# A change to a kernel

A Trainium2 kernel in raw Bass. Each change is traced through the code before it is run; then its result is given, and at the end why.

## The inputs

From the reference program:

~~~python
kernel_name = 'mk_flamingo_gated_d1_seqx_r8_4ef6cb'
~~~

The reference program's inputs, by name, type and shape:

~~~text
x: float32 [32, 128, 128]
ctx_1024: float32 [32, 120, 128]
mask_Bx1x1xS2_ik0: int32 [32, 1, 1, 120]
g_xattn: float32 [1]
g_ffn: float32 [1]
L0_xattn_Wq: float32 [128, 128]
L0_xattn_bq: float32 [128]
L0_xattn_Wk: float32 [128, 128]
L0_xattn_bk: float32 [128]
L0_xattn_Wv: float32 [128, 128]
L0_xattn_bv: float32 [128]
L0_ffn_w_up: float32 [512, 128]
L0_ffn_w_down: float32 [128, 512]
~~~

## The kernel

This version passes the check below. Parts that the changes do not touch are left out, as marked.

~~~python
from contextlib import ExitStack
import concourse.bass as bass
from concourse import mybir
F32 = mybir.dt.float32
F32R = mybir.dt.float32r
BF16 = mybir.dt.bfloat16
I32 = mybir.dt.int32
ALU = mybir.AluOpType
ACT = mybir.ActivationFunctionType
AX = mybir.AxisListType
B, S, D = 32, 128, 128
KV = 120
H, HD = 16, 8
F = 512
NB = 4
QUADS = B // NB
G, J = 4, 4
C = 4
FC = F // 128
FS = 3
LN_EPS = 1e-5
RMS_EPS = 1e-8
SCALE = float(HD) ** -0.5
VC = 32
NT = 3 * G + 1
def flamingo_kernel(nc, x, context, mask, g_xattn, g_ffn, wq, bq, wk, bk, wv, bv, w_up, w_down, out):
    ctx = ExitStack()
    with ctx:
        def sb(name, shape, dt=F32):
            return ctx.enter_context(nc.sbuf_tensor(name, shape, dt))
        def psum(name, shape):
            return ctx.enter_context(nc.psum_tensor(name, shape, F32))
        def sem(name):
            return ctx.enter_context(nc.semaphore(name))
# ... lines 35 to 37 left out
        ones = sb("ones", [128, 128])
# ... lines 39 to 99 left out
        wd_t = sb("wd_t", [128, FC, D], F32R)
        y = sb("y", [S, NB, D])
        y_hi, y_lo = q_hi, q_lo
        act_h = [v[:].rearrange("p b h c -> p (b h c)").rearrange("p (c n) -> p c n", c=FC) for v in v_store]
        squares = p_store[:].rearrange("p g j s -> p g (j s)")
        h_hi = [r[:, 0:FS, :] for r in q_rows]
        h_lo = [k[:].rearrange("p g j b k -> p (g j b k)")[:, 0:FS * NB * S].rearrange("p (c n) -> p c n", c=FS)
                for k in k_slots]
        ffn_t = sb("ffn_t", [D, NB * S])
        square_sum = sb("square_sum", [128, 2, NB * S])
        gelu_warm = sb("gelu_warm", [128, 1])
        mean_sq = sb("mean_sq", [S, NB])
        rms = sb("rms", [S, NB])
        rms_inv = sb("rms_inv", [S, NB])
        out_scale = sb("out_scale", [S, NB])
        ps_s = [psum(f"ps_s{i}", [128, 512]) for i in range(2)]
        ps_st = [psum(f"ps_st{i}", [128, 512]) for i in range(2)]
        ps_o = psum("ps_o", [128, 512])
        ps_t = psum("ps_t", [128, 512])
        ps_p = [psum(f"ps_p{i}", [128, 512]) for i in range(2)]
# ... lines 120 to 183 left out
        stats2_ok = sem("stats2_ok")
# ... lines 185 to 188 left out
        scale2_ok = sem("scale2_ok")
# ... lines 190 to 197 left out
        yt_ps = sem("yt_ps")
        yhi_ok = sem("yhi_ok")
        ylo_ok = sem("ylo_ok")
        hhi_ok = sem("hhi_ok")
        hlo_ok = sem("hlo_ok")
        ft_ok = sem("ft_ok")
        back_ps = sem("back_ps")
        up_ps = sem("up_ps")
        gelu_ok = sem("gelu_ok")
        sq_ok = sem("sq_ok")
        sqsum_ok = sem("sqsum_ok")
        down_ps = sem("down_ps")
        ssq_ps = sem("ssq_ps")
        meansq_ok = sem("meansq_ok")
        rms_ok = sem("rms_ok")
        rmse_ok = sem("rmse_ok")
        rinv_ok = sem("rinv_ok")
        oscale_ok = sem("oscale_ok")
        res_ok = sem("res_ok")
        st_out = sem("st_out")
        EXP0, O0, X20 = 2, 1, 1
        GELU0, SUM0, FT0, RES0 = FC, 1, 1, 1
        up_banks = ps_s + ps_st
        EARLY, LATE = slice(0, B + 1 - 2 * NB), slice(B + 1 - 2 * NB, B + 1)
        block = ctx.enter_context(nc.Block())
        def quads(eng, step):
            with eng.Fori(0, QUADS // 2 - 1) as it:
                for par in range(2):
                    step(it, par, 2)
            step(QUADS // 2 - 1, 0, 1)
            step(QUADS // 2 - 1, 1, 0)
        @block.sync
        def _(sp):
            def load_x(q, par):
                sp.dma_start(xs[:, bass.ds(q * NB + 1, NB), :], x[bass.ds(q * NB, NB)].rearrange("b s d -> s b d")) \
                    .then_inc(ld_x[par], 16)
            sp.dma_start(mask_rows[:], mask).then_inc(ld_masks, 16)
            load_x(0, 0)
            sp.dma_start(context_in[:, 0], context[0:NB].rearrange("b k d -> k b d")).then_inc(ld_ctx[0], 16)
            sp.dma_start(mask_in[:], mask[0:NB].rearrange("b k -> (b k)").rearrange("(o n) -> o n", o=1)
                         .to_broadcast([KV, NB * KV])).then_inc(ld_mask, 16)
# ... lines 239 to 243 left out
            def load_context(q, par):
                sp.dma_start(context_in[:, par], context[bass.ds(q * NB, NB)].rearrange("b k d -> k b d")) \
                    .then_inc(ld_ctx[par], 16)
            def load_mask(q):
                sp.dma_start(mask_in[:], mask[bass.ds(q * NB, NB)].rearrange("b k -> (b k)")
                             .rearrange("(o n) -> o n", o=1).to_broadcast([KV, NB * KV])).then_inc(ld_mask, 16)
# ... lines 250 to 258 left out
            def spread(rows, width, slots, done, half):
                n = NB // 2 * width
                for j in range(J):
                    sp.dma_start(slots[half][32 * j:32 * j + 32, :, j].rearrange("p g b s -> p g (b s)").bitcast(F32),
                                 rows[32 * j:32 * j + 32, :, half * n:(half + 1) * n].bitcast(F32)) \
                        .then_inc(done[half], 16)
            def spread_quad(q, par, first=False):
                if first:
                    sp.wait_ge(pad_ok, 2)
# ... lines 268 to 280 left out
            spread_quad(0, 0, first=True)
            def step(k, par, ahead):
                q = 2 * k + par
                if ahead == 2:
                    sp.wait_ge(invalid_ok, q + 2)
                    load_mask(q + 2)
                    sp.wait_ge(ct_ps, q + 1)
                    load_context(q + 2, par)
                    load_x(q + 2, par)
                if ahead:
                    spread_quad(q + 1, 1 - par)
            quads(sp, step)
            with sp.Fori(0, QUADS) as q:
                sp.wait_ge(res_ok, RES0 + NB * (q + 1))
                sp.dma_start(out[bass.ds(q * NB, NB)].rearrange("b s d -> s b d"),
                             xs[:, bass.ds(q * NB + 1, NB), :]).then_inc(st_out, 16)
            sp.wait_ge(st_out, 16 * QUADS)
        @block.gpsimd
        def _(pool):
            pool.memset(ident[:], 0.0).then_inc(ident_zero, 1)
            pool.wait_ge(ident_zero, 1)
            pool.affine_select(out=ident[:], in_=ident[:], compare_op=ALU.not_equal, fill=1.0, base=0,
                               pattern=[[-1, 128]], channel_multiplier=1).then_inc(ident_ok, 1)
            pool.memset(ones[:], 1.0).then_inc(ones_ok, 1)
            pool.memset(minus_half[:], -0.5).then_inc(power_ok, 1)
            pool.memset(half[:], 0.5).then_inc(power_ok, 1)
            def diagonals(q):
                pool.wait_ge(fill_ok, NB * q + 1)
                for b in range(NB):
                    pool.tensor_tensor(diag[:, b, :], ident[0:KV, 0:KV],
                                       valid[:, bass.ds(q * NB + b, 1)].to_broadcast([KV, KV]), ALU.mult) \
                        .then_inc(diag_ok, 1)
            def deviations(q):
                pool.wait_ge(vareps_ok, q + 1)
                pool.tensor_tensor(rstd[:], var_eps[:], minus_half[:, 0:NB], ALU.pow).then_inc(rstd_ok, 1)
            def add_bias(q):
                pool.wait_ge(xn_ok, NB * (q + 1))
                pool.tensor_tensor(xs[:, bass.ds(q * NB + 1, NB), :], xs[:, bass.ds(q * NB + 1, NB), :],
                                   gated_bias[:].rearrange("p (o n) -> p o n", o=1).to_broadcast([S, NB, D]),
                                   ALU.add).then_inc(xb_ok, 1)
            pool.wait_ge(valid_ok, 1)
            diagonals(0)
# ... lines 323 to 325 left out
            diagonals(1)
            pool.memset(q_slots[0][:].bitcast(F32), 0.0).then_inc(pad_ok, 1)
            deviations(1)
            pool.memset(k_slots[1][:].bitcast(F32), 0.0).then_inc(pad_ok, 1)
            pool.memset(q_slots[1][:].bitcast(F32), 0.0).then_inc(pad_ok, 1)
            pool.memset(v_blocks[1], 0.0).then_inc(vzero_ok, 1)
            pool.wait_ge(gbias_ok, 1)
            add_bias(0)
            add_bias(1)
            def roots(n, cols):
                pool.wait_ge(moments2_ok, 5 * n + 4)
                pool.tensor_tensor(root[:, cols], var2[:, cols], half[:, cols], ALU.pow).then_inc(root_ok, 1)
                pool.wait_ge(moments2_ok, 5 * n + 5)
                pool.tensor_tensor(root_eps[:, cols], var2_eps[:, cols], half[:, cols], ALU.pow) \
                    .then_inc(root_ok, 1)
            def step(k, par, ahead):
                if ahead == 1:
                    roots(0, EARLY)
                if ahead == 2:
                    q = 2 * k + par + 2
                    diagonals(q)
                    deviations(q)
                    add_bias(q)
            quads(pool, step)
            roots(1, LATE)
            def low_parts(q, par):
                for c in range(FS):
                    pool.wait_ge(hhi_ok, FS * q + c + 1)
                    pool.tensor_tensor(h_lo[par][:, c, :], act_h[par][:, c, :], h_hi[par][:, c, :].bitcast(F32),
                                       ALU.subtract).then_inc(hlo_ok, 1)
            low_parts(0, 0)
            def stage(k, par, ahead):
                q = 2 * k + par
                if ahead:
                    low_parts(q + 1, 1 - par)
                pool.wait_ge(meansq_ok, q + 1)
                pool.tensor_tensor(rms[:], mean_sq[:], half[:, 0:NB], ALU.pow).then_inc(rms_ok, 1)
            quads(pool, stage)
        @block.scalar
        def _(act):
            act.wait_ge(ld_gates, 32)
            act.activation(tanh_g[:], gates[:], ACT.Tanh).then_inc(tanh_ok, 1)
            for n in range(3):
                act.wait_ge(wt_ps, n + 1)
                if n < 2:
                    act.activation(w_t[:, n, :], ps_s[n % 2][:, 0:D], ACT.Copy).then_inc(wt_ok, 1)
                else:
                    act.wait_ge(tanh_ok, 1)
                    act.activation(w_t[:, n, :], ps_s[n % 2][:, 0:D], ACT.Copy, scale=tanh_g[:, 0:1]) \
                        .then_inc(wt_ok, 1)
            def evacuate(task, q, par):
                bank = ps_p[task % 2]
                if task == 0:
                    act.wait_ge(xt_ps, q + 1)
                    act.activation(xn_t[:], bank[:], ACT.Copy).then_inc(xt_ok, 1)
                elif task == 1:
                    act.wait_ge(ct_ps, q + 1)
                    act.activation(context_t[:].rearrange("p b k -> p (b k)"), bank[:, 0:NB * KV], ACT.Copy) \
                        .then_inc(ct_ok, 1)
                elif task == 2:
                    act.wait_ge(q_ps, q + 1)
                    act.activation(q_hi[:], bank[:], ACT.Identity, bias=q_bias[:, 0:1]).then_inc(qhi_ok, 1)
                elif task == 3:
                    act.wait_ge(k_ps, q + 1)
                    act.activation(k_hi[:], bank[:, 0:NB * KV], ACT.Identity, bias=k_bias[:, 0:1]) \
                        .then_inc(khi_ok, 1)
                elif task > 8:
                    g = task - 9
                    act.wait_ge(qrows_ps, G * q + g + 1)
                    act.activation(q_rows[par][:, g, :], bank[:], ACT.Copy).then_inc(qrows_ok, 1)
                elif task > 4:
                    g = task - 5
                    act.wait_ge(krows_ps, G * q + g + 1)
                    act.activation(k_rows[par][:, g].rearrange("p b k -> p (b k)"), bank[:, 0:NB * KV], ACT.Copy) \
                        .then_inc(krows_ok, 1)
# ... lines 401 to 403 left out
            for n, dst in enumerate((wu_t[:], wd_t[:].rearrange("p c d -> p (c d)"))):
                act.wait_ge(ternt_ps, n + 1)
                act.activation(dst, ps_st[n][:], ACT.Copy).then_inc(ternt_ok, 1)
            act.activation(att_t[:], ident[:, 0:1].to_broadcast([128, 2 * S]).rearrange("p (a b) -> p a b", a=2),
                           ACT.Identity, bias=1.0, scale=0.0).then_inc(o_ok, O0)
            def high_part(q):
                act.wait_ge(yt_ps, q + 1)
                act.activation(y_hi[:], ps_p[0][:], ACT.Copy).then_inc(yhi_ok, 1)
            def step(k, par, ahead):
                q = 2 * k + par
                for b in range(NB):
                    t = NB * q + b
                    if ahead == 0 and b == 3:
                        high_part(0)
                    for g in range(G):
                        act.wait_ge(st_ps, G * t + g + 1)
                        act.activation(probs[:, g].rearrange("p j s -> p (j s)"), ps_st[g % 2][0:KV, :], ACT.Exp,
                                       scale=SCALE).then_inc(exp_ok, 1)
                        if ahead and b < 3:
                            evacuate(G * b + g, q + 1, 1 - par)
                    if ahead and b == 2:
                        evacuate(NT - 1, q + 1, 1 - par)
                    if ahead == 0 and b == 3:
                        act.activation(gelu_warm[:], tanh_g[:, 0:1], ACT.Gelu)
                    act.wait_ge(o_ps, t + 1)
                    act.activation(att_t[:].rearrange("p a s -> p (a s)"), ps_o[:, 0:2 * S], ACT.Copy) \
                        .then_inc(o_ok, 1)
            quads(act, step)
            def gelus(q, par):
                for c in range(FC):
                    act.wait_ge(up_ps, FC * q + c + 1)
                    act.activation(act_h[par][:, c, :], up_banks[c][:], ACT.Gelu).then_inc(gelu_ok, 1)
            def square(q, par):
                act.wait_ge(sqsum_ok, SUM0 + q)
                for c in range(FC):
                    act.wait_ge(gelu_ok, GELU0 + FC * q + c + 1)
                    act.activation(squares[:, c, :], act_h[par][:, c, :], ACT.Square).then_inc(sq_ok, 1)
            gelus(0, 0)
            high_part(1)
            square(0, 0)
            def stage(k, par, ahead):
                q = 2 * k + par
                if ahead:
                    gelus(q + 1, 1 - par)
                act.wait_ge(down_ps, q + 1)
                act.activation(ffn_t[:], ps_o[:], ACT.Copy).then_inc(ft_ok, 1)
                if ahead == 2:
                    high_part(q + 2)
                if ahead:
                    square(q + 1, 1 - par)
            quads(act, stage)
        @block.tensor
        def _(pe):
            pe.wait_ge(ident_ok, 1)
            pe.wait_ge(maskf_ok, 1)
            pe.transpose(ps_o[0:KV, 0:B], mask_rows_f[:], ident[0:B, 0:B]).then_inc(maskt_ps, 1)
            pe.wait_ge(valid_ok, 1)
            pe.wait_ge(ones_ok, 1)
            pe.matmul(ps_t[0:KV, 0:B], ones[0:KV, 0:KV], valid[:], start=True, stop=True).then_inc(count_ps, 1)
            pe.wait_ge(ld_w, 48)
            for n in range(3):
                if n == 2:
                    pe.wait_ge(wt_ok, 1)
                pe.transpose(ps_s[n % 2][:, 0:D], w_raw[:, n, :], ident[:]).then_inc(wt_ps, 1)
            def prepare(task, k, par, first=False):
                q = 2 * k + par
                bank = ps_p[task % 2]
                if task == 0:
# ... lines 472 to 474 left out
                    for b in range(NB):
                        mm = pe.transpose(bank[:, b * S:(b + 1) * S], xn[:, b, :], ident[:])
                    mm.then_inc(xt_ps, 1)
                elif task == 1:
                    pe.wait_ge(fill_ok, NB * (q + 1) + 1)
                    pe.wait_ge(ld_ctx[par], 16 * (k + 1))
                    for b in range(NB):
                        mm = pe.matmul(bank[:, b * KV:(b + 1) * KV], context_in[:, par, b, :], fill[:, b, :],
                                       start=True, stop=True)
                    mm.then_inc(ct_ps, 1)
                elif task == 2:
                    if first:
                        pe.wait_ge(wt_ok, 3)
                    pe.wait_ge(xt_ok, q + 1)
                    pe.matmul(bank[:], w_t[:, 0, :], xn_t[:], start=True, stop=True).then_inc(q_ps, 1)
                elif task == 3:
                    pe.wait_ge(ct_ok, q + 1)
                    pe.matmul(bank[:, 0:NB * KV], w_t[:, 1, :], context_t[:].rearrange("p b k -> p (b k)"),
                              start=True, stop=True).then_inc(k_ps, 1)
                elif task == 4:
                    pe.wait_ge(qlo_ok, q + 1)
                    for b in range(NB):
                        mm = pe.matmul(bank[0:KV, b * D:(b + 1) * D], context_t[:, b, :], w_t[:, 2, :],
                                       start=True, stop=True)
                    mm.then_inc(v_ps, 1)
                elif task < 9:
                    g = task - 5
# ... lines 502 to 521 left out
            def scores(t, b, par, g, first=False):
                if g >= 2 or not first:
                    pe.wait_ge(max_ok, G * t + g - 1)
                pe.matmul(ps_s[g % 2][:, 0:J * KV], q_rows[par][:, g, b * S:(b + 1) * S],
                          k_slots[b // 2][:, g, :, b % 2, :], start=True, stop=True).then_inc(s_ps, 1)
            def shifted(t, b, par, g):
                pe.wait_ge(exp_ok, EXP0 + G * t + g - 1)
                pe.wait_ge(max_ok, G * t + g + 1)
                bank = ps_st[g % 2][0:KV, :]
                pe.matmul(bank, k_rows[par][:, g, b, :], q_slots[b // 2][:, g, :, b % 2, :], start=True, stop=False)
                for j in range(J):
                    mm = pe.matmul(bank[:, j * S:(j + 1) * S],
                                   neg_max[:, b % 2, J * g + j:J * g + j + 1].to_broadcast([S, KV]),
                                   ident_b[:], start=False, stop=(j == J - 1))
                mm.then_inc(st_ps, 1)
            def products(t, q, b, par, g):
                pe.wait_ge(exp_ok, EXP0 + G * t + g + 1)
                if g == 0:
                    pe.wait_ge(o_ok, O0 + t)
                    if b == 0:
                        pe.wait_ge(v_ok, (G + 2) * (q + 1))
                half_of = slice(0, S) if g < 3 else slice(S, 2 * S)
                for j in range(J):
                    mm = pe.matmul(ps_o[32 * j:32 * j + 32, half_of], v_blocks[par][:, b, J * g + j, :],
                                   probs[:, g, j, :], start=(g in (0, 3)), stop=(g in (2, 3)))
                if g == 3:
                    mm.then_inc(o_ps, 1)
            def turn_back(t):
                pe.wait_ge(o_ok, O0 + t)
                pe.wait_ge(x2_ok, X20 + t)
                for n in range(2):
                    mm = pe.transpose(ps_t[:, n * S:(n + 1) * S], att_t[:, n, :], ident[:])
                mm.then_inc(t_ps, 1)
            for task in range(NT):
                prepare(task, 0, 0, first=True)
            pe.wait_ge(abs_ok, 2)
            pe.matmul(ps_o[:, 0:2], ones[:], abs_sum[:], start=True, stop=True).then_inc(abs_ps, 1)
            pe.wait_ge(qrows_ok, G)
            pe.wait_ge(kslots_ok[0], 16 * J)
# ... lines 561 to 563 left out
            for n in range(2):
                for c in range(FC):
                    mm = pe.transpose(ps_st[n][:, c * 128:(c + 1) * 128], tern[:, n, c * 128:(c + 1) * 128], ident[:])
                mm.then_inc(ternt_ps, 1)
            for g in range(2, G):
                scores(0, 0, 0, g)
# ... lines 570 to 572 left out
            def turn_y(q):
                pe.wait_ge(y_ok, NB * (q + 1))
                for b in range(NB):
                    mm = pe.transpose(ps_p[0][:, b * S:(b + 1) * S], y[:, b, :], ident[:])
                mm.then_inc(yt_ps, 1)
            def step(k, par, ahead):
                q = 2 * k + par
                for b in range(NB):
                    t = NB * q + b
                    if ahead == 0 and b == 3:
                        turn_y(0)
                    if b % 2 == 0:
                        pe.wait_ge(qslots_ok[b // 2], 16 * J * (q + 1))
                    for g in range(G):
                        shifted(t, b, par, g)
                        if g:
                            products(t, q, b, par, g - 1)
                        if g == 1:
                            turn_back(t)
                        if b < 3:
                            if b == 1 and g == 0:
                                pe.wait_ge(kslots_ok[1], 16 * J * (q + 1))
                            scores(t + 1, b + 1, par, g)
                        elif ahead:
                            if g == 0:
                                pe.wait_ge(qrows_ok, G * (q + 2))
                                pe.wait_ge(kslots_ok[0], 16 * J * (q + 2))
                            scores(t + 1, 0, 1 - par, g)
                        if ahead and b < 3:
                            prepare(G * b + g, k + par, 1 - par)
                    if ahead and b == 2:
                        prepare(NT - 1, k + par, 1 - par)
                    products(t, q, b, par, 3)
            quads(pe, step)
            def up(q):
                pe.wait_ge(yhi_ok, q + 1)
                pe.wait_ge(ylo_ok, q + 1)
                for c in range(FC):
                    w = wu_t[:, c * 128:(c + 1) * 128]
                    pe.wait_ge(gelu_ok, FC * q + c + 1)
                    pe.matmul(up_banks[c][:], w, y_hi[:], start=True, stop=False)
                    pe.matmul(up_banks[c][:], w, y_lo[:], start=False, stop=True).then_inc(up_ps, 1)
            def down(q, par):
                pe.wait_ge(ft_ok, FT0 + q)
                for c in range(FS, FC):
                    pe.wait_ge(gelu_ok, GELU0 + FC * q + c + 1)
                    pe.matmul(ps_o[:], wd_t[:, c, :].bitcast(F32), act_h[par][:, c, :], start=(c == FS), stop=False)
                pe.wait_ge(sqsum_ok, SUM0 + q + 1)
                for b in range(NB):
                    for n in range(2):
                        mm = pe.matmul(ps_p[1][:, b:b + 1], square_sum[:, n, b * S:(b + 1) * S], ones[:, 0:1],
                                       start=(n == 0), stop=(n == 1))
                    if b == NB - 1:
                        mm.then_inc(ssq_ps, 1)
                    if b < FS:
                        pe.wait_ge(hhi_ok, FS * q + b + 1)
                        pe.matmul(ps_o[:], wd_t[:, b, :], h_hi[par][:, b, :], start=False, stop=False)
                        pe.wait_ge(hlo_ok, FS * q + b + 1)
                        mm = pe.matmul(ps_o[:], wd_t[:, b, :], h_lo[par][:, b, :], start=False, stop=(b == FS - 1))
                    if b == FS - 1:
                        mm.then_inc(down_ps, 1)
            def turn_out(q):
                pe.wait_ge(ft_ok, FT0 + q + 1)
                pe.wait_ge(res_ok, RES0 + NB * q)
                for b in range(NB):
                    mm = pe.transpose(ps_t[:, b * D:(b + 1) * D], ffn_t[:, b * S:(b + 1) * S], ident[:])
                mm.then_inc(back_ps, 1)
            up(0)
            turn_back(B)
            turn_y(1)
            def stage(k, par, ahead):
                q = 2 * k + par
                if ahead:
                    up(q + 1)
                down(q, par)
                if ahead == 2:
                    turn_y(q + 2)
                turn_out(q)
            quads(pe, stage)
        @block.vector
        def _(dve):
            dve.wait_ge(ld_masks, 16)
            dve.tensor_copy(mask_rows_f[:], mask_rows[:]).then_inc(maskf_ok, 1)
            def ahead_of(k, par, piece, q_before=True):
                q = 2 * k + par
                if piece == 0:
                    dve.wait_ge(ld_mask, 16 * (q + 1))
# ... lines 660 to 665 left out
                elif piece in (2, 3):
# ... lines 667 to 671 left out
                    for b in range(2 * piece - 4, 2 * piece - 2):
                        dve.wait_ge(diag_ok, NB * q + b + 1)
                        dve.scalar_tensor_tensor(out=fill[:, b, :], in0=invalid[:, b, :],
                                                 scalar=valid_share[:, bass.ds(q * NB + b, 1)], in1=diag[:, b, :],
                                                 op0=ALU.mult, op1=ALU.add).then_inc(fill_ok, 1)
                elif piece == 4:
                    for b in range(NB):
                        dve.bn_aggr(moments[:, b, :], stats[:, b, :]).then_inc(moments_ok, 1)
                    dve.wait_ge(moments_ok, NB * (q + 1))
                    dve.tensor_scalar(var_eps[:], moments[:, :, 1], LN_EPS, None, ALU.add).then_inc(vareps_ok, 1)
                else:
                    dve.wait_ge(rstd_ok, q + 1)
                    for b in range(2 * piece - 10, 2 * piece - 8):
                        dve.tensor_scalar(xn[:, b, :], xs[:, q * NB + b + 1, :], moments[:, b, 0:1],
                                          rstd[:, b:b + 1], ALU.subtract, ALU.mult).then_inc(xn_ok, 1)
            piece_at = {(1, 2): 0, (1, 3): 1, (2, 1): 2, (2, 2): 3, (2, 3): 4, (3, 1): 5, (3, 3): 6}
            def evacuate(task, q, par):
                bank = ps_p[task % 2]
                if task == 2:
                    dve.wait_ge(qhi_ok, q + 1)
                    dve.scalar_tensor_tensor(out=q_lo[:], in0=bank[:], scalar=q_bias[:, 0:1],
                                             in1=q_hi[:].bitcast(F32), op0=ALU.add, op1=ALU.subtract) \
                        .then_inc(qlo_ok, 1)
                elif task == 3:
                    dve.wait_ge(khi_ok, q + 1)
                    dve.scalar_tensor_tensor(out=k_lo[:], in0=bank[:, 0:NB * KV], scalar=k_bias[:, 0:1],
                                             in1=k_hi[:].bitcast(F32), op0=ALU.add, op1=ALU.subtract) \
                        .then_inc(klo_ok, 1)
                elif task == 4:
                    dve.wait_ge(v_ps, q + 1)
                    dve.wait_ge(vzero_ok, par + 1)
                    keep = valid[:, bass.ds(q * NB, NB)]
                    for g in range(G):
                        dve.tensor_tensor(v_store[par][0:KV, :, J * g:J * g + J, (g % 3) * HD:(g % 3 + 1) * HD],
                                          bank[0:KV].rearrange("p (b g j i) -> p b g j i", b=NB, g=G, j=J)[:, :, g],
                                          keep.rearrange("p (b o n) -> p b o n", o=1, n=1).to_broadcast([KV, NB, J, HD]),
                                          ALU.mult).then_inc(v_ok, 1)
                    dve.tensor_copy(bass.AP(v_store[par], 24, [[NB * H * VC, KV], [H * VC, NB], [J * VC + 1, 3], [VC, J]]),
                                    keep.rearrange("p (b o n) -> p b o n", o=1, n=1).to_broadcast([KV, NB, 3, J])) \
                        .then_inc(v_ok, 1)
                    dve.tensor_copy(v_blocks[par][:, :, 12:16, 24],
                                    keep.rearrange("p (b o) -> p b o", o=1).to_broadcast([KV, NB, J])) \
                        .then_inc(v_ok, 1)
            def maximum(t, b, g):
                dve.wait_ge(s_ps, G * t + g + 1)
                dve.tensor_reduce(neg_max[:, b % 2, J * g:J * g + J],
                                  ps_s[g % 2][:, 0:J * KV].rearrange("p (j k) -> p j k", j=J),
                                  AX.X, ALU.max, negate=True).then_inc(max_ok, 1)
            def finish(t):
                tb = ps_t[:]
                dve.wait_ge(t_ps, t + 1)
                first = tb[:, 0:128].rearrange("p (j c) -> p j c", j=J)
                second = tb[:, 128:256].rearrange("p (j c) -> p j c", j=J)
                dve.reciprocal(inv_den[:, 0:12].rearrange("p (a j) -> p a j", a=3),
                               first[:, :, 24:27].rearrange("p j a -> p a j")).then_inc(den_ok, 1)
                dve.reciprocal(inv_den[:, 12:16], second[:, :, 24]).then_inc(den_ok, 1)
                dve.wait_ge(den_ok, 2 * t + 1)
                dve.tensor_tensor(att[:, 0:96].rearrange("p (a j i) -> p a j i", a=3, j=J),
                                  first[:, :, 0:24].rearrange("p j (a i) -> p a j i", a=3),
                                  inv_den[:, 0:12].rearrange("p (a j o) -> p a j o", a=3, o=1)
                                  .to_broadcast([S, 3, J, HD]), ALU.mult).then_inc(att_ok, 1)
                dve.wait_ge(den_ok, 2 * t + 2)
                dve.tensor_tensor(att[:, 96:128].rearrange("p (j i) -> p j i", j=J), second[:, :, 0:HD],
                                  inv_den[:, 12:16].rearrange("p (j o) -> p j o", o=1).to_broadcast([S, J, HD]),
                                  ALU.mult).then_inc(att_ok, 1)
                dve.wait_ge(att_ok, 2 * t + 2)
                dve.tensor_tensor(xs[:, t, :], xs[:, t, :], att[:], ALU.add).then_inc(x2_ok, 1)
            def measure(t):
                dve.bn_stats(stats2[:, t], xs[:, t, :]).then_inc(stats2_ok, 1)
            dve.wait_ge(maskt_ps, 1)
            dve.tensor_scalar(valid[:], ps_o[0:KV, 0:B], 0.0, None, ALU.not_equal).then_inc(valid_ok, 1)
            dve.memset(var2[:], 0.0).then_inc(fill_ok, 1)
            ahead_of(0, 0, 1)
            dve.wait_ge(count_ps, 1)
            dve.tensor_scalar(valid_n[:], ps_t[0:KV, 0:B], 1.0, None, ALU.max).then_inc(count_ok, 1)
            dve.wait_ge(stats_ok, NB)
            ahead_of(0, 0, 4)
# ... lines 749 to 751 left out
            dve.wait_ge(valid_ok, 1)
            dve.tensor_tensor(valid_share[:], valid_share[:], valid[:], ALU.mult).then_inc(share_ok, 1)
            ahead_of(0, 0, 0)
            ahead_of(0, 0, 5)
# ... lines 756 to 764 left out
            for n, cs in parts.items():
                for c in cs:
                    last = dve.tensor_copy(
                        select[n][:].rearrange("p g (j c i) -> p g j c i", j=J, c=C)[:, :, :, c, :],
                        ident[:].rearrange("p (g j i) -> p g j i", g=G, j=J))
            last.then_inc(sel_ok, 1)
            dve.memset(v_blocks[0], 0.0).then_inc(vzero_ok, 1)
            evacuate(2, 0, 0)
# ... lines 773 to 775 left out
            dve.wait_ge(ld_bias, 48)
            dve.tensor_scalar(gated_bias[:], v_bias[:], tanh_g[:, 0:1], None, ALU.mult).then_inc(gbias_ok, 1)
            dve.tensor_copy(ident_b[:], ident[:]).then_inc(ident_b_ok, 1)
            for piece in range(5):
# ... lines 780 to 787 left out
            dve.wait_ge(abs_ps, 1)
            dve.tensor_scalar(thresh[:], ps_o[:, 0:2], 1.0 / (F * D), 0.5, ALU.mult, ALU.mult).then_inc(thresh_ok, 1)
            dve.tensor_scalar(neg_thresh[:], ps_o[:, 0:2], 1.0 / (F * D), -0.5, ALU.mult, ALU.mult) \
                .then_inc(thresh_ok, 1)
            dve.wait_ge(thresh_ok, 2)
            for n in range(2):
                dve.tensor_scalar(tern_neg[:, n, :], raws[n], neg_thresh[:, n:n + 1], None, ALU.is_lt).then_inc(neg_ok, 1)
            for n in range(2):
                dve.wait_ge(neg_ok, n + 1)
                dve.scalar_tensor_tensor(out=tern[:, n, :], in0=raws[n], scalar=thresh[:, n:n + 1],
                                         in1=tern_neg[:, n, :], op0=ALU.is_gt, op1=ALU.subtract) \
                    .then_inc(tern_ok, 1)
            dve.memset(xs[:, 0, :], 0.0).then_inc(x2_ok, X20)
            dve.memset(inv_den[:], 0.0).then_inc(exp_ok, EXP0)
            dve.memset(out_scale[:], 0.0).then_inc(gelu_ok, GELU0)
            for g in range(G):
                maximum(0, 0, g)
            dve.wait_ge(x2_ok, X20)
            def moments_of(n, cols):
                even, odd = stats2[:, cols, 0], stats2[:, cols, 1]
                dve.tensor_tensor(mean2[:, cols], even[:, :, 1], odd[:, :, 1], ALU.add).then_inc(moments2_ok, 1)
                dve.tensor_tensor(mean_gap[:, cols], even[:, :, 1], odd[:, :, 1], ALU.subtract).then_inc(moments2_ok, 1)
                dve.tensor_tensor(var2[:, cols], even[:, :, 2], odd[:, :, 2], ALU.add).then_inc(moments2_ok, 1)
                dve.wait_ge(moments2_ok, 5 * n + 3)
                dve.tensor_scalar(mean2[:, cols], mean2[:, cols], 0.5, None, ALU.mult).then_inc(gap_ok, 1)
                dve.scalar_tensor_tensor(out=mean_gap[:, cols], in0=mean_gap[:, cols], scalar=0.25,
                                         in1=mean_gap[:, cols], op0=ALU.mult, op1=ALU.mult).then_inc(gap_ok, 1)
                dve.wait_ge(gap_ok, 2 * n + 2)
                dve.scalar_tensor_tensor(out=var2[:, cols], in0=var2[:, cols], scalar=1.0 / D, in1=mean_gap[:, cols],
                                         op0=ALU.mult, op1=ALU.add).then_inc(moments2_ok, 1)
                dve.wait_ge(moments2_ok, 5 * n + 4)
                dve.tensor_scalar(var2_eps[:, cols], var2[:, cols], LN_EPS, None, ALU.add).then_inc(moments2_ok, 1)
            def scales_of(n, cols):
                dve.wait_ge(root_ok, 2 * n + 2)
                dve.scalar_tensor_tensor(out=ffn_den[:, cols], in0=root_eps[:, cols], scalar=RMS_EPS,
                                         in1=root[:, cols], op0=ALU.mult, op1=ALU.add).then_inc(den2_ok, 1)
                dve.wait_ge(den2_ok, n + 1)
                dve.reciprocal(ffn_scale[:, cols], ffn_den[:, cols]).then_inc(scale2_ok, 1)
            def norm(q):
                for b in range(NB):
                    dve.tensor_scalar(y[:, b, :], xs[:, q * NB + b + 1, :],
                                      mean2[:, bass.ds(q * NB + b + 1, 1)], ffn_scale[:, bass.ds(q * NB + b + 1, 1)],
                                      ALU.subtract, ALU.mult).then_inc(y_ok, 1)
            def low_part(q):
                dve.wait_ge(yhi_ok, q + 1)
                dve.tensor_tensor(y_lo[:], ps_p[0][:], y_hi[:].bitcast(F32), ALU.subtract).then_inc(ylo_ok, 1)
            def step(k, par, ahead):
                q = 2 * k + par
                for b in range(NB):
                    t = NB * q + b
                    for g in range(G):
                        if g == 2:
                            dve.wait_ge(x2_ok, X20 + t + 1)
                        if b < 3 or ahead:
                            maximum(t + 1, b + 1, g)
                        if g == 2:
                            measure(t)
                        if ahead == 1 and (b, g) == (0, 3):
                            dve.wait_ge(stats2_ok, B + 1 - 2 * NB)
                            moments_of(0, EARLY)
                        if ahead == 0 and (b, g) == (1, 3):
                            scales_of(0, EARLY)
                        if ahead == 0 and (b, g) == (2, 3):
                            dve.wait_ge(scale2_ok, 1)
                            norm(0)
                        if ahead == 0 and (b, g) == (3, 1):
                            low_part(0)
                        if ahead == 0 and (b, g) == (3, 2):
                            dve.wait_ge(yt_ps, 1)
                            norm(1)
                        if ahead == 2 and (b, g) in piece_at:
                            ahead_of(k + 1, par, piece_at[b, g])
                        if ahead and b < 3:
                            evacuate(G * b + g, q + 1, 1 - par)
                        if g == 1:
                            if b == 1:
                                dve.wait_ge(xb_ok, q + 1)
                            finish(t)
            quads(dve, step)
            dve.memset(square_sum[:], 0.0).then_inc(sqsum_ok, SUM0)
            dve.memset(rms_inv[:], 0.0).then_inc(res_ok, RES0)
            dve.memset(out_scale[:], 0.0).then_inc(ft_ok, FT0)
            finish(B)
            dve.wait_ge(x2_ok, X20 + B + 1)
            measure(B)
            dve.wait_ge(stats2_ok, B + 1)
            moments_of(1, LATE)
            def high_parts(q, par):
                for c in range(FS):
                    dve.wait_ge(gelu_ok, GELU0 + FC * q + c + 1)
                    dve.tensor_copy(h_hi[par][:, c, :], act_h[par][:, c, :]).then_inc(hhi_ok, 1)
            high_parts(0, 0)
            low_part(1)
            scales_of(1, LATE)
            dve.wait_ge(scale2_ok, 2)
            def add_squares(q):
                dve.wait_ge(sq_ok, FC * (q + 1))
                dve.tensor_tensor(square_sum[:], squares[:, 0:2, :], squares[:, 2:4, :], ALU.add).then_inc(sqsum_ok, 1)
            add_squares(0)
            def stage(k, par, ahead):
                q = 2 * k + par
                if ahead == 2:
                    dve.wait_ge(yt_ps, q + 2)
                    norm(q + 2)
                if ahead:
                    high_parts(q + 1, 1 - par)
                dve.wait_ge(ssq_ps, q + 1)
                dve.tensor_scalar(mean_sq[:], ps_p[1][:, 0:NB], 1.0 / F, None, ALU.mult).then_inc(meansq_ok, 1)
                if ahead == 2:
                    low_part(q + 2)
                if ahead:
                    add_squares(q + 1)
                dve.wait_ge(rms_ok, q + 1)
                dve.tensor_scalar(rms_inv[:], rms[:], RMS_EPS, None, ALU.add).then_inc(rmse_ok, 1)
                dve.wait_ge(rmse_ok, q + 1)
                dve.reciprocal(rms_inv[:], rms_inv[:]).then_inc(rinv_ok, 1)
                dve.wait_ge(rinv_ok, q + 1)
                dve.tensor_scalar(out_scale[:], rms_inv[:], tanh_g[:, 1:2], None, ALU.mult).then_inc(oscale_ok, 1)
                dve.wait_ge(oscale_ok, q + 1)
                dve.wait_ge(back_ps, q + 1)
                for b in range(NB):
                    dve.scalar_tensor_tensor(out=xs[:, q * NB + b + 1, :], in0=ps_t[:, b * D:(b + 1) * D],
                                             scalar=out_scale[:, b:b + 1], in1=xs[:, q * NB + b + 1, :],
                                             op0=ALU.mult, op1=ALU.add).then_inc(res_ok, 1)
            quads(dve, stage)
_INS = ["x", "ctx_1024", "mask_Bx1x1xS2_ik0", "g_xattn", "g_ffn", "L0_xattn_Wq", "L0_xattn_bq", "L0_xattn_Wk",
        "L0_xattn_bk", "L0_xattn_Wv", "L0_xattn_bv", "L0_ffn_w_up", "L0_ffn_w_down"]
def kernel(**inputs):
    import numpy as np
    import concourse.bacc as bacc
    from concourse.bass_utils import run_bass_kernel_spmd
    nc = bacc.Bacc("TRN2", target_bir_lowering=False, num_devices=1)
    arrays, args = {}, []
    for name in _INS:
        a = np.ascontiguousarray(inputs[name])
        if name.startswith("mask"):
            a = a.reshape(B, KV)
        arrays[f"in_{name}"] = a
        args.append(nc.dram_tensor(f"in_{name}", a.shape, mybir.dt.from_np(a.dtype), kind="ExternalInput").ap())
    out = nc.dram_tensor("out_0", (B, S, D), F32, kind="ExternalOutput").ap()
    flamingo_kernel(nc, *args, out)
    r = run_bass_kernel_spmd(nc, [arrays], core_ids=[0])
    return r.results[0]["out_0"]
~~~

## The check

Each version is built for the chip and then run in the instruction-level simulator with its race detector on. The run must end, and the outputs must be finite and agree with the reference within bounds. A version can fail by a data race, a semaphore race, a deadlock, NaN or inf, wrong values, a read of memory that it has not written, or a refusal by the build. The simulator fills memory that was never written with NaN and refuses most reads of bytes that still belong to an earlier tile.

## Change 1, to the kernel above

~~~diff
--- before.py
+++ after.py
@@ -107,6 +107,7 @@
                 for k in k_slots]
         ffn_t = sb("ffn_t", [D, NB * S])
         square_sum = sb("square_sum", [128, 2, NB * S])
+        pair_sum = sb("pair_sum", [128, 2, NB * S])
         gelu_warm = sb("gelu_warm", [128, 1])
         mean_sq = sb("mean_sq", [S, NB])
         rms = sb("rms", [S, NB])
@@ -211,6 +212,7 @@
         meansq_ok = sem("meansq_ok")
         rms_ok = sem("rms_ok")
         rmse_ok = sem("rmse_ok")
+        pairs_ok = sem("pairs_ok")
         rinv_ok = sem("rinv_ok")
         oscale_ok = sem("oscale_ok")
         res_ok = sem("res_ok")
@@ -218,7 +220,7 @@
         EXP0, O0, X20 = 2, 1, 1
         GELU0, SUM0, FT0, RES0 = FC, 1, 1, 1
         up_banks = ps_s + ps_st
-        EARLY, LATE = slice(0, B + 1 - 2 * NB), slice(B + 1 - 2 * NB, B + 1)
+        SEGMENTS = (slice(0, B + 1 - 2 * NB), slice(B + 1 - 2 * NB, B + 1 - NB), slice(B + 1 - NB, B + 1))
         block = ctx.enter_context(nc.Block())
         def quads(eng, step):
             with eng.Fori(0, QUADS // 2 - 1) as it:
@@ -226,6 +228,12 @@
                     step(it, par, 2)
             step(QUADS // 2 - 1, 0, 1)
             step(QUADS // 2 - 1, 1, 0)
+        def quads_deep(eng, step):
+            with eng.Fori(0, QUADS // 2 - 2) as it:
+                for par in range(2):
+                    step(it, par, 3)
+            for last in range(4):
+                step(QUADS // 2 - 2 + last // 2, last % 2, 3 - last)
         @block.sync
         def _(sp):
             def load_x(q, par):
@@ -332,35 +340,37 @@
             pool.wait_ge(gbias_ok, 1)
             add_bias(0)
             add_bias(1)
-            def roots(n, cols):
+            def roots(n):
+                cols = SEGMENTS[n]
                 pool.wait_ge(moments2_ok, 5 * n + 4)
                 pool.tensor_tensor(root[:, cols], var2[:, cols], half[:, cols], ALU.pow).then_inc(root_ok, 1)
                 pool.wait_ge(moments2_ok, 5 * n + 5)
                 pool.tensor_tensor(root_eps[:, cols], var2_eps[:, cols], half[:, cols], ALU.pow) \
                     .then_inc(root_ok, 1)
             def step(k, par, ahead):
-                if ahead == 1:
-                    roots(0, EARLY)
+                if ahead < 2:
+                    roots(1 - ahead)
                 if ahead == 2:
                     q = 2 * k + par + 2
                     diagonals(q)
                     deviations(q)
                     add_bias(q)
             quads(pool, step)
-            roots(1, LATE)
             def low_parts(q, par):
                 for c in range(FS):
                     pool.wait_ge(hhi_ok, FS * q + c + 1)
                     pool.tensor_tensor(h_lo[par][:, c, :], act_h[par][:, c, :], h_hi[par][:, c, :].bitcast(F32),
                                        ALU.subtract).then_inc(hlo_ok, 1)
             low_parts(0, 0)
+            roots(2)
+            low_parts(1, 1)
             def stage(k, par, ahead):
                 q = 2 * k + par
-                if ahead:
-                    low_parts(q + 1, 1 - par)
                 pool.wait_ge(meansq_ok, q + 1)
                 pool.tensor_tensor(rms[:], mean_sq[:], half[:, 0:NB], ALU.pow).then_inc(rms_ok, 1)
-            quads(pool, stage)
+                if ahead >= 2:
+                    low_parts(q + 2, par)
+            quads_deep(pool, stage)
         @block.scalar
         def _(act):
             act.wait_ge(ld_gates, 32)
@@ -445,12 +455,12 @@
                 q = 2 * k + par
                 if ahead:
                     gelus(q + 1, 1 - par)
-                act.wait_ge(down_ps, q + 1)
-                act.activation(ffn_t[:], ps_o[:], ACT.Copy).then_inc(ft_ok, 1)
                 if ahead == 2:
                     high_part(q + 2)
                 if ahead:
                     square(q + 1, 1 - par)
+                act.wait_ge(down_ps, q + 1)
+                act.activation(ffn_t[:], ps_o[:], ACT.Copy).then_inc(ft_ok, 1)
             quads(act, stage)
         @block.tensor
         def _(pe):
@@ -612,25 +622,26 @@
                     pe.wait_ge(gelu_ok, FC * q + c + 1)
                     pe.matmul(up_banks[c][:], w, y_hi[:], start=True, stop=False)
                     pe.matmul(up_banks[c][:], w, y_lo[:], start=False, stop=True).then_inc(up_ps, 1)
+            def sum_squares(b, par):
+                return pe.matmul(ps_p[1][:, NB * par + b:NB * par + b + 1], square_sum[:, par, b * S:(b + 1) * S],
+                                 ones[:, 0:1], start=True, stop=True)
             def down(q, par):
                 pe.wait_ge(ft_ok, FT0 + q)
                 for c in range(FS, FC):
                     pe.wait_ge(gelu_ok, GELU0 + FC * q + c + 1)
                     pe.matmul(ps_o[:], wd_t[:, c, :].bitcast(F32), act_h[par][:, c, :], start=(c == FS), stop=False)
                 pe.wait_ge(sqsum_ok, SUM0 + q + 1)
-                for b in range(NB):
-                    for n in range(2):
-                        mm = pe.matmul(ps_p[1][:, b:b + 1], square_sum[:, n, b * S:(b + 1) * S], ones[:, 0:1],
-                                       start=(n == 0), stop=(n == 1))
-                    if b == NB - 1:
-                        mm.then_inc(ssq_ps, 1)
-                    if b < FS:
-                        pe.wait_ge(hhi_ok, FS * q + b + 1)
-                        pe.matmul(ps_o[:], wd_t[:, b, :], h_hi[par][:, b, :], start=False, stop=False)
-                        pe.wait_ge(hlo_ok, FS * q + b + 1)
-                        mm = pe.matmul(ps_o[:], wd_t[:, b, :], h_lo[par][:, b, :], start=False, stop=(b == FS - 1))
-                    if b == FS - 1:
-                        mm.then_inc(down_ps, 1)
+                for c in range(FS):
+                    pe.wait_ge(hhi_ok, FS * q + c + 1)
+                    pe.matmul(ps_o[:], wd_t[:, c, :], h_hi[par][:, c, :], start=False, stop=False)
+                    pe.wait_ge(hlo_ok, FS * q + c + 1)
+                    mm = pe.matmul(ps_o[:], wd_t[:, c, :], h_lo[par][:, c, :], start=False, stop=(c == FS - 1))
+                    if c < FS - 1:
+                        sum_squares(c, par)
+                mm.then_inc(down_ps, 1)
+                for b in range(FS - 1, NB):
+                    mm = sum_squares(b, par)
+                mm.then_inc(ssq_ps, 1)
             def turn_out(q):
                 pe.wait_ge(ft_ok, FT0 + q + 1)
                 pe.wait_ge(res_ok, RES0 + NB * q)
@@ -644,9 +655,9 @@
                 q = 2 * k + par
                 if ahead:
                     up(q + 1)
-                down(q, par)
                 if ahead == 2:
                     turn_y(q + 2)
+                down(q, par)
                 turn_out(q)
             quads(pe, stage)
         @block.vector
@@ -684,7 +695,7 @@
                     for b in range(2 * piece - 10, 2 * piece - 8):
                         dve.tensor_scalar(xn[:, b, :], xs[:, q * NB + b + 1, :], moments[:, b, 0:1],
                                           rstd[:, b:b + 1], ALU.subtract, ALU.mult).then_inc(xn_ok, 1)
-            piece_at = {(1, 2): 0, (1, 3): 1, (2, 1): 2, (2, 2): 3, (2, 3): 4, (3, 1): 5, (3, 3): 6}
+            piece_at = {(0, 0): 0, (1, 2): 1, (1, 3): 2, (2, 0): 4, (2, 1): 3, (2, 2): 5, (2, 3): 6}
             def evacuate(task, q, par):
                 bank = ps_p[task % 2]
                 if task == 2:
@@ -803,7 +814,9 @@
             for g in range(G):
                 maximum(0, 0, g)
             dve.wait_ge(x2_ok, X20)
-            def moments_of(n, cols):
+            def moments_of(n):
+                cols = SEGMENTS[n]
+                dve.wait_ge(stats2_ok, cols.stop)
                 even, odd = stats2[:, cols, 0], stats2[:, cols, 1]
                 dve.tensor_tensor(mean2[:, cols], even[:, :, 1], odd[:, :, 1], ALU.add).then_inc(moments2_ok, 1)
                 dve.tensor_tensor(mean_gap[:, cols], even[:, :, 1], odd[:, :, 1], ALU.subtract).then_inc(moments2_ok, 1)
@@ -817,7 +830,8 @@
                                          op0=ALU.mult, op1=ALU.add).then_inc(moments2_ok, 1)
                 dve.wait_ge(moments2_ok, 5 * n + 4)
                 dve.tensor_scalar(var2_eps[:, cols], var2[:, cols], LN_EPS, None, ALU.add).then_inc(moments2_ok, 1)
-            def scales_of(n, cols):
+            def scales_of(n):
+                cols = SEGMENTS[n]
                 dve.wait_ge(root_ok, 2 * n + 2)
                 dve.scalar_tensor_tensor(out=ffn_den[:, cols], in0=root_eps[:, cols], scalar=RMS_EPS,
                                          in1=root[:, cols], op0=ALU.mult, op1=ALU.add).then_inc(den2_ok, 1)
@@ -843,10 +857,13 @@
                         if g == 2:
                             measure(t)
                         if ahead == 1 and (b, g) == (0, 3):
-                            dve.wait_ge(stats2_ok, B + 1 - 2 * NB)
-                            moments_of(0, EARLY)
+                            moments_of(0)
+                        if ahead == 0 and (b, g) == (1, 0):
+                            moments_of(1)
                         if ahead == 0 and (b, g) == (1, 3):
-                            scales_of(0, EARLY)
+                            scales_of(0)
+                        if ahead == 0 and (b, g) == (2, 2):
+                            scales_of(1)
                         if ahead == 0 and (b, g) == (2, 3):
                             dve.wait_ge(scale2_ok, 1)
                             norm(0)
@@ -870,33 +887,37 @@
             finish(B)
             dve.wait_ge(x2_ok, X20 + B + 1)
             measure(B)
-            dve.wait_ge(stats2_ok, B + 1)
-            moments_of(1, LATE)
+            moments_of(2)
             def high_parts(q, par):
                 for c in range(FS):
                     dve.wait_ge(gelu_ok, GELU0 + FC * q + c + 1)
                     dve.tensor_copy(h_hi[par][:, c, :], act_h[par][:, c, :]).then_inc(hhi_ok, 1)
+            def add_squares(q, par):
+                for n in range(2):
+                    dve.wait_ge(sq_ok, FC * q + 2 * n + 2)
+                    dve.tensor_tensor(pair_sum[:, n, :], squares[:, 2 * n, :], squares[:, 2 * n + 1, :], ALU.add) \
+                        .then_inc(pairs_ok, 1)
+                dve.wait_ge(pairs_ok, 2 * q + 2)
+                dve.tensor_tensor(square_sum[:, par, :], pair_sum[:, 0, :], pair_sum[:, 1, :], ALU.add) \
+                    .then_inc(sqsum_ok, 1)
             high_parts(0, 0)
             low_part(1)
-            scales_of(1, LATE)
-            dve.wait_ge(scale2_ok, 2)
-            def add_squares(q):
-                dve.wait_ge(sq_ok, FC * (q + 1))
-                dve.tensor_tensor(square_sum[:], squares[:, 0:2, :], squares[:, 2:4, :], ALU.add).then_inc(sqsum_ok, 1)
-            add_squares(0)
+            dve.wait_ge(yt_ps, 2)
+            norm(2)
+            add_squares(0, 0)
+            scales_of(2)
+            high_parts(1, 1)
+            low_part(2)
+            add_squares(1, 1)
+            dve.wait_ge(scale2_ok, 3)
             def stage(k, par, ahead):
                 q = 2 * k + par
-                if ahead == 2:
-                    dve.wait_ge(yt_ps, q + 2)
-                    norm(q + 2)
-                if ahead:
-                    high_parts(q + 1, 1 - par)
                 dve.wait_ge(ssq_ps, q + 1)
-                dve.tensor_scalar(mean_sq[:], ps_p[1][:, 0:NB], 1.0 / F, None, ALU.mult).then_inc(meansq_ok, 1)
-                if ahead == 2:
-                    low_part(q + 2)
-                if ahead:
-                    add_squares(q + 1)
+                dve.tensor_scalar(mean_sq[:], ps_p[1][:, NB * par:NB * par + NB], 1.0 / F, None, ALU.mult) \
+                    .then_inc(meansq_ok, 1)
+                if ahead == 3:
+                    dve.wait_ge(yt_ps, q + 3)
+                    norm(q + 3)
                 dve.wait_ge(rms_ok, q + 1)
                 dve.tensor_scalar(rms_inv[:], rms[:], RMS_EPS, None, ALU.add).then_inc(rmse_ok, 1)
                 dve.wait_ge(rmse_ok, q + 1)
@@ -909,7 +930,13 @@
                     dve.scalar_tensor_tensor(out=xs[:, q * NB + b + 1, :], in0=ps_t[:, b * D:(b + 1) * D],
                                              scalar=out_scale[:, b:b + 1], in1=xs[:, q * NB + b + 1, :],
                                              op0=ALU.mult, op1=ALU.add).then_inc(res_ok, 1)
-            quads(dve, stage)
+                if ahead >= 2:
+                    high_parts(q + 2, par)
+                if ahead == 3:
+                    low_part(q + 3)
+                if ahead >= 2:
+                    add_squares(q + 2, par)
+            quads_deep(dve, stage)
 _INS = ["x", "ctx_1024", "mask_Bx1x1xS2_ik0", "g_xattn", "g_ffn", "L0_xattn_Wq", "L0_xattn_bq", "L0_xattn_Wk",
         "L0_xattn_bk", "L0_xattn_Wv", "L0_xattn_bv", "L0_ffn_w_up", "L0_ffn_w_down"]
 def kernel(**inputs):
~~~

### Trace

1. The diff, hunk by hunk.
 - New SBUF `pair_sum` [128, 2, 512] F32, 4096 bytes a partition; new semaphore `pairs_ok`.
 - `EARLY, LATE` become `SEGMENTS`: columns 0-24, 25-28, 29-32. New `quads_deep`, `ahead` up to 3.
 - Pool: `roots(n)` in three calls; `low_parts` runs two quads ahead.
 - ScalarE: `high_part` and `square` move before the `down_ps` wait.
 - TensorE: `sum_squares` writes `ps_p[1]` columns 4*par+b; `down_ps` fires before `ssq_ps`; `turn_y` moves before `down`.
 - VectorE: `piece_at` is reordered; `moments_of`/`scales_of` take n; `add_squares` uses `pair_sum`; `norm`, `high_parts`, `low_part` and `add_squares` move earlier.

2. `quads_deep` trips. Fori covers it = 0, 1, so q = 0..3 with ahead 3. The tail gives q = 4, 5, 6, 7 with ahead 3, 2, 1, 0. `norm(q+3)` reaches quad 7 and `high_parts(q+2)` reaches quad 7. The coverage is exact.

3. Segments. Quad q uses columns 4q+1..4q+4, so quads 0-5 lie in segment 0, quad 6 in segment 1 and quad 7 in segment 2. `moments_of(1)` at q=7, (1,0) waits `stats2_ok` 29; t=28 was measured at (0,2). Pool issues `roots(1)` at ahead 0, which gives `root_ok` 4 for `scales_of(1)`. `roots(2)` follows `low_parts(0, 0)`, whose `hhi_ok` 3 comes before `scales_of(2)`. Norms 0-2 need segment 0 only, and `scale2_ok` 3 is awaited before norm 3. All of this closes.

4. Is there a cycle in the FFN? TensorE stage 0: `up(1)`, `turn_y(2)` (y_ok 12, from the prelude `norm(2)`), `down(0)`. ScalarE: `gelus(1)`, `high_part(2)` (yt_ps 3), `square(1)` (sqsum_ok 2), then down_ps 1. VectorE's prelude `low_part(2)` needs yhi_ok 3, which these supply. In a middle trip, `low_part(q+3)` at the end of VectorE stage q needs `turn_y(q+3)` in TensorE stage q+1. That follows `up(q+2)`, whose ylo_ok q+3 is already met, and `turn_out(q)`, which needs only res_ok 1+4q. No cycle appears.

5. Buffer reuse. `h_hi[par]` is rewritten for q+2 after `ssq_ps` q+1, which is the last matmul of `down(q)`. `act_h[par]` is rewritten after `down_ps` q+1. `square_sum[:, par]` for q+2 is also behind `ssq_ps` q+1. `pair_sum` is written before its read under `pairs_ok` 2q+2, and `square(q+1)` waits for the final add. `y_hi` and `y_lo` are rewritten only after yt_ps, behind `up` on the TensorE queue. These close.

6. Does anything order writes to bank `ps_p[1]` after VectorE's `mean_sq` read of the previous quad? Formerly `add_squares(q+1)` was issued after that read, so the `sqsum_ok` wait in `down(q+1)` covered it. Now `add_squares` runs two quads ahead. For `down(1)`, `turn_y(3)` first waits y_ok 16, from `norm(3)`, issued after the stage-0 read; that covers it up to stage 5.

7. Stage 6 has ahead 1 and no `turn_y`. `down(6)` waits ft_ok 7 (from ScalarE), sqsum_ok 8 (VectorE stage 4), and hhi_ok/hlo_ok for quad 6 (stage 4). `up(7)` waits ylo_ok 8, from `low_part(7)` in stage 4. `turn_out(5)` waits res_ok 21, which is quad 4. None of them follows the stage-5 read of `ps_p[1][:, 4:8]`. `sum_squares(0, 0)` writes column 0 of that same bank. The Trainium skill's PSUM page says two engines in one bank and quadrant collide even at disjoint columns. Double-buffering inside a bank does not close this. Same bytes are safe: `down(7)` follows res_ok 25. So the read of quad 5 against the write of quad 6, and likewise 6 against 7, are unordered bank accesses, although timing may keep them apart.

8. The new `piece_at`. Piece 0 at (0,0) needs `ld_mask` for q+2; SP issues it after `invalid_ok` q+2, met in the previous step. The slot waits in `spread_quad` are partly left out, so only the printed order supports this. Pieces 2 and 3 rewrite `fill` after task 4 (v_ps at (1,0)), which is later than the TensorE read in task 1. Pieces 5 and 6 rewrite `xn` after `qhi_ok`, later than task 0.

9. Piece 4 runs `dve.bn_aggr(moments[:, b, :], stats[:, b, :])` with no `stats_ok` wait printed in its branch. The prelude puts `dve.wait_ge(stats_ok, NB)` in front of its own call. Which wait covers it in the loop? Before the change piece 1 (the stats) stood at (1,3) and piece 4 at (2,3). Between them, at (2,2), stood `dve.wait_ge(x2_ok, X20 + t + 1)`, met by the add of `finish` at (2,1), a later instruction on this FIFO engine. That covered the stats.

10. Now piece 1 is at (1,2) and piece 4 at (2,0). The x2_ok wait of (1,2) comes before piece 1 and the next one is at (2,2), after piece 4. `maximum(t+1, b+1, 0)` at (2,0) waits for scores of task 4q+3, g=0. TensorE gates those with `max_ok` 4(4q+3)-1, whose last increment is `maximum(4q+2, .., 2)`, issued at (1,2) before piece 1. `diag_ok` in piece 2 comes from Pool, gated by fills of older quads. The printed waits therefore leave the read of `stats` unordered with its write.

11. Is a same-engine read after write harmless? The Trainium skill's VectorE page says DRAIN does not make it safe without a semaphore, although it measured one intervening operation as enough to remove the stale read. Here a maximum, two fills and another maximum intervene, so values are likely right. A detector working from semaphores still sees no order, and this kernel waits on `den_ok`, `att_ok` and `scale2_ok` for such pairs. Lines 667-671 of `ahead_of` are left out and could hold a wait; nothing printed does. This pair occurs from the first trip, q=0.

12. Operands. The split adds use SBUF F32 inputs from partition 0; `sum_squares` is an F32 matmul with one output column. All legal. SBUF grows by 4096 bytes and the total cannot be formed.

13. Weighing. Deadlock, coverage and values look sound. Two orders that the old placement supplied are gone: `stats` to `bn_aggr`, met first and present on every trip by the printed lines, and the `ps_p[1]` read against later square sums in the last two stages. Both point to a data race, with the hidden waits as the main doubt.

Verdict before the run: it fails with a data race (chance of passing: 30 in 100).

### Result

The version failed with a data race.

~~~text
PsumBankConflict: PSUM bank conflict (core 0): PE WRITE(ps_p1) and the earlier DVE READ(ps_p1) both use PSUM bank 7, partitions 0-31, and nothing orders them: the earlier instruction is DVE instruction #719 and engine PE is only synchronized with DVE instructions through #718.
Prior Instruction I-4061 : DVE TensorScalarPtr wait:S[ssq_ps]>=6 out=[dt.float32@mean_sq_set:[[4, 128], [1, 4]]] in=[dt.float32@ps_p1_set+4:[[512, 128], [1, 4]], 0.001953125] op0=AluOpType.mult reverse0=False op1=AluOpType.bypass reverse1=False apply_transpose=False is_tensor_scalar_addr=False is_scalar_tensor_tensor=False is_tensor_tensor_scan=False negate_second_output=False  update:S[meansq_ok]++1
Current Instruction I-2648 :  PE Matmult out=[dt.float32@ps_p1_set:[[512, 128], [1, 1]]] in=[dt.float32@ones_set:[[128, 128], [1, 1]], dt.float32@square_sum_set:[[1024, 128], [1, 128]]] start_tensor_calc=True stop_tensor_calc=True tile_size=(128, 128) tile_position=(0, 0) 
~~~

## Trying a fix

Step 7 found this fault: DVE #719, behind `ssq_ps` 6, reads quad 5's sums at `ps_p1` column 4, while PE's `sum_squares(0, 0)` for quad 6 writes column 0 of bank 7. PE is ordered only through DVE #718. A wait on `meansq_ok` is missing.

~~~diff
--- before.py
+++ after.py
@@ -646,4 +646,5 @@
                 pe.wait_ge(ft_ok, FT0 + q + 1)
                 pe.wait_ge(res_ok, RES0 + NB * q)
+                pe.wait_ge(meansq_ok, q + 1)
                 for b in range(NB):
                     mm = pe.transpose(ps_t[:, b * D:(b + 1) * D], ffn_t[:, b * S:(b + 1) * S], ident[:])
~~~

`turn_out(q)` now holds TensorE until `mean_sq` of quad q has been read, so every later `sum_squares` follows it, both 5 to 6 and 6 to 7. No cycle arises: that read needs only `ssq_ps` q+1, already issued in `down(q)`, and earlier VectorE work needs nothing after `turn_out(q)`. The next `meansq_ok` increment follows this wait. The `stats` doubt remains, but the run got past those loops, so the left-out lines likely cover it. Chance of passing: 88 in 100.

The patched version passed the check.

The run confirms that the added order clears the reported conflict; the patched version was not run on a chip. The patch cures the fault but adds more order than needed: `turn_out(q)` writes only `ps_t`, yet its transposes now wait for the `mean_sq` read, an overlap given up on every quad. The same wait before the next quad's first `sum_squares` would suffice. The forecast's view of `stats` guessed at left-out lines.

## Why change 1 failed

The rule comes from the message and the PSUM page: two different engines must be ordered in one bank and quadrant, even at disjoint columns. Alternating columns keeps the sums of neighbouring quads in different bytes, but it does not order the two engines' accesses to the bank.

In the kernel before the change `add_squares(q+1)` followed the read of quad q, so the `sqsum_ok` wait in `down(q+1)` ordered the bank.

By the PSUM page an actual overlap raises PSUM_COLLISION and can return wrong data. Whether these two accesses overlap on a chip is not run.

The trace in hindsight. The forecast was right. Steps 6 and 7 decided it: they hold, and name exactly the reported pair.

Step 13 is false in "met first and present on every trip": the checker ran past the attention loop without naming `stats` and stopped at the `ps_p1` pair. The patched version keeps the same `piece_at` and passes, so the checker does not object to that placement. Steps 9 to 11 counted the printed waits correctly but rested on left-out lines of `ahead_of`; what orders `stats` there is not printed. Step 8 also leaned partly on unseen lines. The pass settles its doubt, and the deadlock question of step 4, for the simulator only. Step 4 is also false in saying that `turn_out(q)` "needs only res_ok 1+4q": the code has it wait for `ft_ok` q+2 as well, from ScalarE's copy after `down_ps` q+1. Its finding of no cycle stands.

To carry over. When a producer step is moved further ahead, recheck each PSUM bank whose earlier read was ordered only through that step's semaphore, especially in the tail trips where another covering wait drops out. Splitting columns within one bank does not replace that order.
